# A change to a kernel

A Trainium2 kernel in raw Bass. Each change is traced through the code before it is run; then its result is given, and at the end why.

## The inputs

From the reference program:

~~~python
kernel_name = 'mk_perceiver_d2_seqx_r4_71cb23'
~~~

The reference program's inputs, by name, type and shape:

~~~text
x: float32 [2, 256, 256]
ctx_512: float32 [2, 4096, 128]
L0_xattn_Wq: float32 [256, 256]
L0_xattn_Wkv: float32 [512, 128]
L0_xattn_Wo: float32 [256, 256]
L0_attn_conv_w: float32 [256, 1, 4]
L0_attn_conv_b: float32 [256]
L0_attn_A: float32 [256, 16]
L0_attn_Bp_w: float32 [16, 256]
L0_attn_Bp_b: float32 [16]
L0_attn_Cp_w: float32 [16, 256]
L0_attn_Cp_b: float32 [16]
L0_attn_D: float32 [256]
L0_attn_gate_w: float32 [256, 256]
L0_attn_gate_b: float32 [256]
L0_attn_out_w: float32 [256, 256]
L0_attn_out_b: float32 [256]
L0_attn_ln_g: float32 [256]
L0_attn_ln_b: float32 [256]
L0_ffn_w_freq_real: float32 [256, 256]
L0_ffn_w_freq_imag: float32 [256, 256]
L0_ffn_bias: float32 [256]
L1_xattn_Wq: float32 [256, 256]
L1_xattn_bq: float32 [256]
L1_xattn_Wk: float32 [128, 256]
L1_xattn_bk: float32 [256]
L1_xattn_Wv: float32 [128, 256]
L1_xattn_bv: float32 [256]
L1_attn_wq: float32 [256, 256]
L1_attn_bq: float32 [256]
L1_attn_wk: float32 [256, 256]
L1_attn_bk: float32 [256]
L1_attn_wv: float32 [256, 256]
L1_attn_bv: float32 [256]
L1_attn_wo: float32 [256, 256]
L1_attn_bo: float32 [256]
L1_ffn_W1: float32 [8, 1024, 256]
L1_ffn_W2: float32 [8, 256, 1024]
L1_ffn_Wr: float32 [8, 256]
~~~

## The kernel

This version passes the check below. Parts that the changes do not touch are left out, as marked.

~~~python
from contextlib import ExitStack
import numpy as np
import concourse.bass as bass
from concourse import mybir
F32 = mybir.dt.float32
F32R = mybir.dt.float32r
U32 = mybir.dt.uint32
ALU = mybir.AluOpType
ACT = mybir.ActivationFunctionType
AX = mybir.AxisListType
P = 128
B, L, D = 2, 256, 256
T = B * L
NT = T // P
QT = L // P
KF = D // P
S, LAT = 4096, 128
H, DH = 16, 16
SCALE = DH ** -0.5
EPS = 1e-5
NST, TAPS = 16, 4
E, F = 8, 1024
FT = F // P
TOPU = 5
HU = H * TOPU
GH = 4
NG = B * H // GH
KT = S // P
CK = 1024
NC = S // CK
PK = 512
NPC = B * S // PK
RB = 3 * DH
RS = 2 * RB
VW = GH * (DH + 1)
UNITS = 32
MAX_STEPS = 27
TURN_STEP = 29
PRING = 4
ARENA = 11936
TURNS = {0: 1, 1: 2, 3: 3, 4: 4, 5: 5, 6: 6}
KST, VST = 16 * 2, 16
LOADQ, LOADK = 16 * 6, 16 * 3
VECS = ("L0_attn_conv_b", "L0_attn_D", "L0_attn_gate_b", "L1_xattn_bq", "L1_xattn_bk", "L1_attn_bq", "L1_attn_bk")
PACK = (("L0_attn_gate_w", D), ("L0_attn_out_w", D), ("L0_attn_Bp_w", NST), ("L0_attn_Cp_w", NST), ("L0_attn_Bp_w", NST),
        ("L0_attn_Cp_w", NST), ("L1_xattn_Wq", D), ("L1_xattn_Wk", LAT), ("L1_attn_wq", D), ("L1_attn_wk", D),
        ("L1_attn_wv", D), ("L1_attn_wo", D), ("L1_ffn_Wr", E), ("L0_attn_conv_w", TAPS), ("L0_attn_A", NST))
AS_IS = ("L1_xattn_Wq", "L0_attn_conv_w", "L0_attn_A")
ROWS = ("L0_attn_out_b", "L0_attn_ln_g", "L0_attn_ln_b", "L0_ffn_bias", "L1_xattn_bv", "L1_attn_bv", "L1_attn_bo",
        "L1_attn_bq")
def perceiver(nc, a):
    ctx = ExitStack()
    with ctx:
        def sb(name, shape, dt=F32):
            return ctx.enter_context(nc.sbuf_tensor(name, shape, dt))
        def sem(name):
            return ctx.enter_context(nc.semaphore(name))
        ps = ctx.enter_context(nc.psum_tensor("ps", [P, 8, 512], F32))
        def f32(v):
            return v.bitcast(F32)
        k_stack = sb("k_stack", [P, 2, 2, S], F32R)
        qm_stack = sb("qm_stack", [P, 2, 2, 2 * L], F32R)
        qe_stack = sb("qe_stack", [P, 2, 2, 2 * L], F32R)
        k_hi = sb("k_hi", [P, 2, 2, PK], F32R)
        k_lo = sb("k_lo", [P, 2, 2, PK], F32R)
        xn_hi = sb("xn_hi", [P, KF, T], F32R)[:, :, :]
        xn_lo = sb("xn_lo", [P, KF, T], F32R)[:, :, :]
        nm_t = sb("nm", [P, 8], F32R)
        ident_r = sb("ident_r", [P, P], F32R)
        bc_hl = sb("bc_hl", [64, T], F32R)
        sel_n = sb("sel_n", [64, 2 * NST], F32R)
        nm4 = sb("nm4", [1, L], F32R)
        ones_r = sb("ones_r", [1, P], F32R)
        q_hi = k_stack[:, 1, 0, 0:2 * T].rearrange("p (c t) -> p c t", c=2)
        q_lo = k_stack[:, 1, 0, 2 * T:4 * T].rearrange("p (c t) -> p c t", c=2)
        ident = sb("ident", [P, P])
        X = sb("X", [P, NT, D])
        xn = sb("xn", [P, NT, D])
        xnT = sb("xnT", [P, KF, T])
        stats = sb("stats", [P, NT, 6])
        mv = sb("mv", [P, NT, 2])
        minus_half = sb("minus_half", [P, NT])
        rstd = sb("rstd", [P, NT])
        w_a = sb("w_a", [P, KF, D])
        w_kv = sb("w_kv", [P, 2 * D])
        w_o = sb("w_o", [P, NG // B, D])
        w_all = sb("w_all", [P, KF, sum(n for _, n in PACK)])
        col = [0]
        def packed(*names):
            n = sum(w for _, w in names)
            v = w_all[:, :, col[0]:col[0] + n]
            col[0] += n
            return v
        w_gate, w_out, bc_w, w_q1, w_k1 = (packed(*PACK[i:j]) for i, j in ((0, 1), (1, 2), (2, 6), (6, 7), (7, 8)))
        w5 = [packed(PACK[i]) for i in range(8, 12)]
        w_r, conv_w, a_log = (packed(PACK[i]) for i in range(12, 15))
        bc_b = sb("bc_b", [64, 1])
        vecs = sb("vecs", [P, len(VECS), KF])
        a_dec = sb("a_dec", [P, KF, NST])
# ... lines 100 to 107 left out
        def carve(*shape):
            n = int(np.prod(shape))
            v = arena[:, off[0]:off[0] + n]
            off[0] += n
            assert off[0] <= ARENA, off[0]
            names = "abcd"[:len(shape)]
            if len(shape) == 1:
                return v
            return v.rearrange("p (%s) -> p %s" % (" ".join(names), " ".join(names)),
                               **{c: s for c, s in zip(names[1:], shape[1:])})
        v_grp = carve(2, KT, VW)
        probs = carve(PRING, 512)
        o_raw = carve(NG + 1, L)
        cx = carve(2, PK)
        v_stage = carve(2, NG // B, PK // P, VW)
        mxp = carve(8, NC)
        k_full = o_raw[:, 0:NG, :].rearrange("p g l -> p (g l)").rearrange("p (r k f) -> p r k f", r=2, k=2)
        off[0] = 0
        dft = carve(5, KF, D)
        wf = carve(2, KF, D)
        uf = carve(2, KF, D)
        assert off[0] <= 2 * KT * VW + PRING * 512 + (NG + 1) * L
        off[0] = 2 * KT * VW + PRING * 512 + (NG + 1) * L
        o_sum = carve(2, L)
        o_n = carve(NG, L)
        head_ones_t = sb("head_ones", [P, P])
        head_ones = head_ones_t[:, :]
# ... lines 135 to 186 left out
        w1, w2 = (carve(KF, F), w1_1), (w2_0, w2_1)
        parts6 = k_stack[:, :, :, :].rearrange("p a b k -> p (a b k)")
        def part6(i, par, n):
            lo = (4 * par + i) * KF * F
            return parts6[:, lo:lo + KF * F].rearrange("p (a b) -> p a b", a=n)
        w1_hi, w1_lo = ([part6(i, par, KF) for par in range(2)] for i in (0, 1))
        w2_hi, w2_lo = ([part6(i, par, FT) for par in range(2)] for i in (2, 3))
        stage1 = [v[:, :, :, :].rearrange("p a b k -> p (a b) k") for v in (qm_stack, qe_stack, k_hi, k_lo)]
        h_hi = [stage1[ft // 4][:, ft % 4, :] for ft in range(FT)]
        h_lo = [stage1[2 + ft // 4][:, ft % 4, :] for ft in range(FT)]
# ... lines 197 to 214 left out
        def flat6(v):
            return v.rearrange("p a b -> p (a b)")
        umask3 = sb("umask3", [HU, H, TOPU])
        umask = sb("umask", [HU, 8])
# ... lines 219 to 221 left out
        qd = nc.dram_tensor("q_parts", [2, NG, GH * DH, L], F32, kind="Internal").ap()
        kd = nc.dram_tensor("k_parts", [2, NG, GH * DH, S], F32, kind="Internal").ap()
        vd = nc.dram_tensor("v_parts", [NG, P, KT, VW], F32, kind="Internal").ap()
        sems = {}
        def s(name):
            if name not in sems:
                sems[name] = ctx.enter_context(nc.semaphore(name))
            return sems[name]
        block = ctx.enter_context(nc.Block())
        def scaled_rows(v, n):
            return v.unsqueeze(1).to_broadcast([P, n, D])
        @block.sync
        def _(sp):
# ... lines 235 to 242 left out
            def store_parts(b, nb, n, par):
                sp.wait_ge(s("kl_done"), 2 * n + 2)
                for i, part in enumerate((k_hi, k_lo)):
                    sp.dma_start(kd[i, 4 * b:4 * b + 4, :, bass.ds(nb * PK, PK)].rearrange(
                        "(c g) r k -> (g r) c k", g=2), f32(part[:, par, :, :])).then_inc(s(f"k_out{par}"), 16)
                sp.wait_ge(s("v_done"), 2 * n + 2 + 2)
                sp.dma_start(vd[4 * b:4 * b + 4, :, bass.ds(nb * 4, 4), :].rearrange("g p k v -> p g k v"),
                             v_stage[:, par, :, :, :]).then_inc(s(f"v_out{par}"), 16)
            def load_q(buf, name, g, par):
                for ab in range(2):
                    for blk, hl in enumerate((0, 0, 1)):
                        r = blk * 2 * DH + ab * DH
                        src = qd[hl, bass.ds(g, 1)].rearrange("g (r a d) q -> d (g r) a q", a=2, d=DH)[:, :, ab, :]
                        sp.dma_start(f32(buf[r:r + DH, par, :, ab * L:(ab + 1) * L]), src).then_inc(s(f"{name}{par}"), 16)
            def load_k(g, par, c):
                for blk, hl in enumerate((0, 1, 0)):
                    src = kd[hl, bass.ds(g, 1), :, c * CK:(c + 1) * CK].rearrange("g (r d) k -> d (g r) k", d=2 * DH)
                    sp.dma_start(f32(k_stack[blk * 2 * DH:(blk + 1) * 2 * DH, par, :, c * CK:(c + 1) * CK]), src
                                 ).then_inc(s(f"ks_in{par}{c}"), 16)
            def load_v(g, par):
                sp.dma_start(v_grp[:, par, :, :], vd[bass.ds(g, 1)].rearrange("g p k v -> p (g k) v")
                             ).then_inc(s(f"vs_in{par}"), 16)
            def chunk_traffic(b, nb, par, last=False):
                n = b * NPC // B + nb
                if not last:
                    sp.wait_ge(s("kv_ready"), 4 * n + 4)
                    load_ctx(n + 2, par)
                store_parts(b, nb, n, par)
            for n in range(NPC):
# ... lines 272 to 280 left out
                elif n == 3:
                    sp.wait_ge(s("q_out"), 16 * 2 * B)
                    sp.wait_ge(s("q_zero"), 1)
                    load_q(qm_stack, "qm_in", 0, 0)
                if n in (3, 5, 7, 9):
# ... lines 286 to 289 left out
                elif n == 11:
                    for p2 in range(2):
                        sp.wait_ge(s(f"v_out{p2}"), VST * (NC + 1))
                    sp.wait_ge(s("dft_done"), 1)
                    sp.wait_ge(s("q_zero"), 2)
                    load_q(qe_stack, "qe_in", 0, 0)
                    load_v(0, 0)
                elif n == 12:
# ... lines 298 to 300 left out
            for c in range(2, NC):
                load_k(1, 1, c)
            load_q(qe_stack, "qe_in", 1, 1)
            load_v(1, 1)
            for par in range(2):
                sp.wait_ge(s(f"k_out{par}"), KST * (NPC // 2 + 1))
                sp.wait_ge(s(f"v_out{par}"), VST * (NPC // 2 + 1))
            with sp.Fori(0, NG // 2 - 1) as i:
                for par in range(2):
                    g = i * 2 + par
                    sp.wait_ge(s("mx_ready"), (g + 1) * UNITS)
                    load_q(qm_stack, "qm_in", g + 2, par)
                    for c in range(NC):
                        sp.wait_ge(s("s_ready"), 2 * KT * g + 2 * (KT // NC) * (c + 1))
                        load_k(g + 2, par, c)
                    load_q(qe_stack, "qe_in", g + 2, par)
                    sp.wait_ge(s("pv_done"), KT * (g + 1) + 2)
                    load_v(g + 2, par)
# ... lines 319 to 325 left out
            def load_w1(e, par):
                sp.dma_start(w1[par].unsqueeze(1), a["w1T"][bass.ds(e, 1)].rearrange("e (c p) f -> p e c f", p=P)
                             ).then_inc(s(f"w1_in{par}"), 16)
            def load_w2(e, par):
                sp.dma_start(w2[par].unsqueeze(1), a["w2T"][bass.ds(e, 1)].rearrange("e (c p) d -> p e c d", p=P)
                             ).then_inc(s(f"w2_in{par}"), 16)
# ... lines 332 to 350 left out
            def step(ins):
                steps[0] += 1
                ins.then_inc(s("pool_step"), 1)
                pool.wait_ge(s("pool_step"), steps[0])
            def rstd_of(k):
                pool.wait_ge(s("ln_var"), k + 1)
                pool.tensor_tensor(rstd[:, :], mv[:, :, 1], minus_half[:, :], ALU.pow).then_inc(s("ln_rstd"), 1)
            def onezero(view, conds, fill=0.0):
                step(pool.memset(view, 1.0))
                for op, base, pat, mul in conds:
                    step(pool.affine_select(out=view, in_=view, compare_op=op, fill=fill, base=base,
                                            pattern=pat, channel_multiplier=mul))
# ... lines 363 to 412 left out
            def w1_low(e, par):
                pool.wait_ge(s("w1_hi_ready"), e + 1)
                pool.tensor_tensor(flat6(w1_lo[par]), flat6(w1[par]), f32(flat6(w1_hi[par])), ALU.subtract
                                   ).then_inc(s("w1_split"), 1)
            def w2_low(e, par):
                pool.wait_ge(s("w2_hi_ready"), e + 1)
                pool.tensor_tensor(flat6(w2_lo[par]), flat6(w2[par]), f32(flat6(w2_hi[par])), ALU.subtract
                                   ).then_inc(s("w2_split"), 1)
# ... lines 421 to 436 left out
            w2_low(0, 0)
            w1_low(1, 1)
            w2_low(1, 1)
            with pool.Fori(1, E // 2) as i:
                for par in range(2):
                    w1_low(2 * i + par, par)
                    w2_low(2 * i + par, par)
        @block.scalar
        def _(act):
            act.sem_inc(s("v_done"), 2)
            act.sem_inc(s("k_copied"), 2)
            act.sem_inc(s("p_ready"), 2)
            act.sem_inc(s("o_evac"), 1)
            act.sem_inc(s("hs_ready"), 4)
            act.wait_ge(s("x_in"), 16)
            act.dma_start(wf[:, :, :, :], a["freqT"].rearrange("m (c p) n -> p m c n", p=P)).then_inc(s("dft_in"), 16)
            act.dma_start(dft[:, :, :, :], a["dft"].rearrange("m (c p) n -> p m c n", p=P)).then_inc(s("dft_in"), 16)
            def xnT_0(k):
                act.wait_ge(s("ln_tr"), TURNS[k])
                act.activation(xnT[:, 0, :], ps[:, 6, :], ACT.Copy).then_inc(s("lnT_a"), 1)
            def project_out(n, par, turn, more=True):
                act.wait_ge(s(f"k_out{par}"), KST * (turn + 1))
                for k in range(2):
                    act.wait_ge(s("kv_ready"), 4 * n + k + 1)
                    act.activation(k_hi[:, par, k, :], ps[:, 4 + k, :], ACT.Copy)
                    act.activation(k_full[:, par, k, :], ps[:, 4 + k, :], ACT.Copy).then_inc(s("k_copied"), 1)
                act.wait_ge(s(f"v_out{par}"), VST * (turn + 1))
                for k in range(2):
                    act.wait_ge(s("kv_ready"), 4 * n + k + 3)
                    for kk in range(2):
                        dst = v_stage[:, par, :, 2 * k + kk, :].rearrange("p g (j v) -> p g j v", v=DH + 1)
                        src = ps[:, 6 + k, kk * D:(kk + 1) * D].rearrange("p (g j v) -> p g j v", g=4, j=GH)
                        ins = act.activation(dst[:, :, :, 0:DH], src, ACT.Copy)
                    ins.then_inc(s("v_done"), 1)
                    if k == 1 and more:
                        act.dma_start(cx[:, par, :], a["ctxT"][:, bass.ds((n + 2) * PK, PK)]
                                      ).then_inc(s(f"cx_in{par}"), 16)
            act.wait_ge(s("v_ones"), 1)
            for n in range(2):
                project_out(n, n, 0)
            act.wait_ge(s("ln_tr"), 1)
            act.activation(xnT[:, 0, :], ps[:, 2, :], ACT.Copy).then_inc(s("lnT_a"), 1)
            for c in range(KF):
                act.wait_ge(s("q_ready"), c + 1)
                act.activation(q_hi[:, c, :], ps[:, c, :], ACT.Copy).then_inc(s("q_hi_ready"), 1)
            project_out(2, 0, 1)
            act.wait_ge(s("uf_ready"), 1)
            act.activation(uf[:, :, :, :].rearrange("p a b c -> p (a b c)"),
                           ps[:, 0:2, :].rearrange("p a b -> p (a b)"), ACT.Copy).then_inc(s("uf_done"), 1)
            project_out(3, 1, 1)
            with act.Fori(1, NPC // 4 - 1) as i:
                for u4 in range(4):
                    project_out(4 * i + u4, u4 % 2, 2 * i + u4 // 2)
            for n in range(NPC - 4, NPC):
                project_out(n, n % 2, n // 2, more=n + 2 < NPC)
            act.dma_start(w_all[:, :, :], a["packed"].rearrange("(c p) n -> p c n", p=P)).then_inc(s("w_in"), 16)
            act.dma_start(w_v1[:, :], a["wv1"]).then_inc(s("w_in"), 16)
            act.dma_start(bc_b[:, :], a["bc_b"]).then_inc(s("w_in"), 16)
            act.dma_start(vecs[:, :, :], a["vecs"]).then_inc(s("w_in"), 16)
            act.dma_start(rows[:, :, :], a["rows"].unsqueeze(0).to_broadcast([P, len(ROWS), D])
                          ).then_inc(s("w_in"), 16)
            def exp_pass(g, par):
                for st in range(KT):
                    for bk in range(2):
                        act.wait_ge(s("s_ready"), 2 * KT * g + 2 * st + bk + 1)
                        act.wait_ge(s("pv_done"), KT * g + st + 1)
                        act.activation(probs[:, (2 * st + bk) % PRING, :], ps[:, 4 + bk, :], ACT.Exp,
                                       scale=SCALE).then_inc(s("p_ready"), 1)
                    if st == 2:
                        act.wait_ge(s("pv_done"), KT * g + 2)
                        act.activation(o_raw[:, bass.ds(g, 1), :], ps[:, 7 - par, 0:L].unsqueeze(1),
                                       ACT.Copy).then_inc(s("o_evac"), 1)
            act.wait_ge(s("kl_done"), 2 * NPC)
            act.wait_ge(s("pv_zero"), 1)
            with act.Fori(0, NG // 2 - 1) as i:
                for par in range(2):
                    exp_pass(2 * i + par, par)
            for par in range(2):
                exp_pass(NG - 2 + par, par)
            act.wait_ge(s("pv_done"), KT * NG + 2)
            act.activation(o_raw[:, NG, :], ps[:, 7, 0:L], ACT.Copy).then_inc(s("o_evac"), 1)
            act.wait_ge(s("w_in"), 16 * 5)
            act.activation(a_dec[:, :, :], a_log[:, :, :], ACT.Exp).then_inc(s("act_step"), 1)
            act.wait_ge(s("act_step"), 1)
            act.activation(a_dec[:, :, :], a_dec[:, :, :], ACT.Exp, scale=-1.0).then_inc(s("a_dec_ready"), 1)
            xnT_0(1)
            for c in range(KF):
                act.wait_ge(s("conv_ready"), c + 1)
                act.activation(u[:, c, :], conv[:, c, :], ACT.Silu).then_inc(s("u_ready"), 1)
            for c in range(KF):
                act.wait_ge(s("gate_mm"), c + 1)
                act.activation(gate[:, c, :], ps[:, c, :], ACT.Silu, bias=vecs[:, GB, c:c + 1]
                               ).then_inc(s("gate_ready"), 1)
            for n in range(NST):
                act.wait_ge(s("c_ready"), n + 1)
                if n >= 2:
                    act.wait_ge(s("hc_ready"), 2 * (n - 1))
                act.activation(c_bc[:, n % 2, :], ps[:, 2 + n % 2, :], ACT.Copy).then_inc(s("c_bc_ready"), 1)
            xnT_0(3)
            def w1_high(e, par, i):
                act.wait_ge(s(f"w1_in{par}"), 16 * (i + 1))
                act.activation(flat6(w1_hi[par]), flat6(w1[par]), ACT.Copy).then_inc(s("w1_hi_ready"), 1)
            def w2_high(e, par, i):
                act.wait_ge(s(f"w2_in{par}"), 16 * (i + 1))
                act.activation(flat6(w2_hi[par]), flat6(w2[par]), ACT.Copy).then_inc(s("w2_hi_ready"), 1)
            xnT_0(4)
            for c in range(KF):
                act.wait_ge(s("q1_mm"), c + 1)
                act.activation(q1T[:, c, :], ps[:, c, :], ACT.Identity, bias=vecs[:, BQ1, c:c + 1]
                               ).then_inc(s("q1_ready"), 1)
            for b in range(B):
                for un in range(8):
                    k = b * 8 + un
                    act.wait_ge(s("s4_ready"), k + 1)
                    if k >= 2:
                        act.wait_ge(s("av4_done"), k - 1)
                        act.wait_ge(s("p4_summed"), k - 1)
                    act.activation(p4[:, k % 2, :], ps[:, 4 + 2 * (k % 2):6 + 2 * (k % 2), :].rearrange(
                        "p a b -> p (a b)"), ACT.Exp).then_inc(s("p4_ready"), 1)
            xnT_0(5)
            for c in range(KF):
                act.wait_ge(s("qk5_mm"), c + 1)
                ins = act.activation(qT5[:, c, :], ps[:, c, :], ACT.Identity, bias=vecs[:, BQ5, c:c + 1])
            ins.then_inc(s("q5_ready"), 1)
            for c in range(KF):
                act.wait_ge(s("qk5_mm"), c + 3)
                ins = act.activation(kT5[:, c, :], ps[:, 2 + c, :], ACT.Identity, bias=vecs[:, BK5, c:c + 1])
            ins.then_inc(s("k5_ready"), 1)
            w1_high(0, 0, 0)
            for b in range(B):
                act.wait_ge(s("ss5_ready"), b + 1)
                act.wait_ge(s("nm5_ready"), b + 1)
                act.activation(p5[0:HU, b, :], ps[0:HU, 2 + b, 0:L], ACT.Exp, scale=SCALE, bias=c5[0:HU, b, 0:1],
                               accum_out=sum5[0:HU, b:b + 1]).then_inc(s("p5_ready"), 1)
            xnT_0(6)
            w2_high(0, 0, 0)
            act.wait_ge(s("r_ready"), 1)
            act.activation(p6.rearrange("p a b -> p (a b)"), r6.rearrange("p a b -> p (a b)"), ACT.Exp
                           ).then_inc(s("r_exp"), 1)
            def expert(e, between):
                for ft in range(FT):
                    act.wait_ge(s("hm_ready"), FT * e + ft + 1)
                    act.wait_ge(s("h_split"), FT * e + ft + 1)
                    act.activation(h_f[:, ft % 4, :], ps[:, ft % 4, :], ACT.Silu).then_inc(s("hs_ready"), 1)
                    if ft in between:
                        between[ft]()
            def w2_next(e, par, i):
                act.wait_ge(s("y_ready"), e)
                w2_high(e + 1, 1 - par, i)
# ... lines 586 to 593 left out
        def _(pe):
            def mm(out, lhsT, rhs, start=True, stop=True):
                return pe.matmul(out, lhsT, rhs, start=start, stop=stop, skip_group_check=True)
            pe.sem_inc(s("pv_done"), 2)
            def transpose_xn(k, bank=6):
                pe.wait_ge(s("ln_xn"), TURNS[k])
                for c in range(KF):
                    for j in range(NT):
                        ins = pe.transpose(ps[:, bank + c, j * P:(j + 1) * P], xn[:, j, c * P:(c + 1) * P], ident[:, :])
                ins.then_inc(s("ln_tr"), 1)
                pe.wait_ge(s("lnT_a"), TURNS[k])
                pe.wait_ge(s("lnT_d"), TURNS[k])
            def project(par, i, m):
                n = 2 * i + par
                if m == 0:
                    pe.wait_ge(s(f"cx_in{par}"), 16 * (i + 1))
                if m < 2:
                    pe.wait_ge(s("k_copied"), 2 * n + m + 1)
                    ins = mm(ps[:, 4 + m, :], w_kv[:, m * P:(m + 1) * P], cx[:, par, :])
                else:
                    pe.wait_ge(s("v_done"), 2 * n + m - 1)
                    for kk in range(2):
                        t = 2 * (m - 2) + kk
                        ins = mm(ps[:, 4 + m, kk * D:(kk + 1) * D], cx[:, par, t * P:(t + 1) * P], w_kv[:, D:2 * D])
                ins.then_inc(s("kv_ready"), 1)
            pe.wait_ge(s("wkv_in"), 16)
            for n in range(2):
                for m in range(4):
                    project(n, 0, m)
            pe.wait_ge(s("pool_step"), 3)
            transpose_xn(0, 2)
            pe.wait_ge(s("w0_in"), 16)
            for m in range(KF):
                for c in range(KF):
                    ins = mm(ps[:, m, :], w_a[:, c, m * P:(m + 1) * P], xnT[:, c, :], c == 0, c == KF - 1)
                ins.then_inc(s("q_ready"), 1)
            for m in range(4):
                project(0, 1, m)
            pe.wait_ge(s("dft_in"), 32)
            pe.wait_ge(s("q_hi_ready"), KF)
            pe.wait_ge(s("q_lo_ready"), KF)
            terms = (((0, 0), (1, 2)), ((0, 1), (1, 0)))
            for r in range(2):
                for m in range(KF):
                    n = 0
                    for wi, ti in terms[r]:
                        for c in range(KF):
                            ins = mm(ps[:, r, m * D:(m + 1) * D], wf[:, wi, c, m * P:(m + 1) * P], dft[:, ti, c, :],
                                     n == 0, n == 3)
                            n += 1
            ins.then_inc(s("uf_ready"), 1)
            for m in range(4):
                project(1, 1, m)
            pe.wait_ge(s("uf_done"), 1)
            for m in range(KF):
                n = 0
                for r in range(2):
                    for c in range(KF):
                        ins = mm(ps[:, 2, m * D:(m + 1) * D], dft[:, 3 + r, c, m * P:(m + 1) * P], uf[:, r, c, :],
                                 n == 0, n == 3)
                        n += 1
            ins.then_inc(s("m_mm"), 1)
            def max_half(g, par, k):
                un, hf = k // 2, k % 2
                c, j, qt = un // 8, (un % 8) // 2, un % 2
                if k == 0:
                    pe.wait_ge(s(f"qm_in{par}"), LOADQ * grp(g, par))
                if k % 16 == 0:
                    pe.wait_ge(s(f"ks_in{par}{c}"), LOADK * grp(g, par))
                if k == 0 and not (isinstance(g, int) and g == 0):
                    pe.wait_ge(s("nm_row"), g)
                if hf == 0:
                    pe.wait_ge(s("mx_used"), UNITS * g + un + 1)
                q0 = (j % 2) * L + qt * P
                k0 = c * CK + hf * 512
                ins = mm(ps[:, 2 * (un % 2) + hf, :], qm_stack[0:RS, par, j // 2, q0:q0 + P],
                         k_stack[0:RS, par, j // 2, k0:k0 + 512])
                if hf == 1:
                    ins.then_inc(s("mx_ready"), 1)
            def grp(g, par):
                if isinstance(g, int):
                    return g // 2 + 1
                return loads[0]
            loads = [None]
            def max_turn(g):
                pe.wait_ge(s("nm_ready"), g + 1)
                for c in range(8):
                    ins = mm(ps[0:1, c // 4, (c % 4) * P:(c % 4 + 1) * P], nm_t[:, c:c + 1], ident_r[:, :])
                ins.then_inc(s("nmt_ready"), 1)
            def scores(g, par, st, bk):
                if st == 0 and bk == 0:
                    pe.wait_ge(s(f"qe_in{par}"), LOADQ * grp(g, par))
                    pe.wait_ge(s("nm_row"), (g + 1))
                pe.wait_ge(s("p_ready"), 2 * KT * g + 2 * st + bk + 1)
                for ab in range(2):
                    ins = mm(ps[:, 4 + bk, ab * L:(ab + 1) * L],
                             k_stack[0:RS + 1, par, bk, st * P:(st + 1) * P],
                             qe_stack[0:RS + 1, par, bk, ab * L:(ab + 1) * L])
                ins.then_inc(s("s_ready"), 1)
            def values(g, par, st):
                if st == 0:
                    pe.wait_ge(s(f"vs_in{par}"), 16 * grp(g, par))
                    pe.wait_ge(s("o_evac"), g + 1)
                pe.wait_ge(s("p_ready"), 2 * KT * g + 2 * st + 4)
                for j in range(GH):
                    ins = mm(ps[32 * j:32 * j + DH + 1, 6 + par, 0:L],
                             v_grp[:, par, st, j * (DH + 1):(j + 1) * (DH + 1)],
                             probs[:, (2 * st + j // 2) % PRING, (j % 2) * L:(j % 2 + 1) * L], st == 0, st == KT - 1)
                ins.then_inc(s("pv_done"), 1)
            def halves_at(st, slot):
                return [k for k in range(2 * UNITS) if 3 * k * MAX_STEPS // (2 * UNITS) == 3 * st + slot]
            def group_pass(g, par, following, load_now, load_next):
                def max_part(st, slot):
                    if following:
                        loads[0] = load_next
                        for k in halves_at(st, slot):
                            max_half(g + 1, 1 - par, k)
                def scores_part(st, bk):
                    if st + 1 < KT:
                        loads[0] = load_now
                        scores(g, par, st + 1, bk)
                    elif following:
                        loads[0] = load_next
                        scores(g + 1, 1 - par, 0, bk)
                for st in range(KT):
                    scores_part(st, 0)
                    max_part(st, 0)
                    scores_part(st, 1)
                    max_part(st, 1)
                    if following and st == TURN_STEP:
                        max_turn(g + 1)
                    loads[0] = load_now
                    values(g, par, st)
                    max_part(st, 2)
            un = 0
            for n in range(4, NPC):
                for m in range(4):
                    project(n % 2, n // 2, m)
                    if n >= 5 and m >= 1 and un < UNITS:
                        if un == 0:
                            pe.wait_ge(s("m_ready"), 1)
                        max_half(0, 0, 2 * un)
                        max_half(0, 0, 2 * un + 1)
                        un += 1
            max_turn(0)
            pe.wait_ge(s("k_copied"), 2 * NPC + 2)
            pe.wait_ge(s("v_done"), 2 * NPC + 2)
            pe.wait_ge(s("pv_zero"), 1)
            pe.wait_ge(s("ones_rows"), 2)
            for bk in range(2):
                scores(0, 0, 0, bk)
            with pe.Fori(0, NG // 2 - 1) as i:
                group_pass(2 * i, 0, True, i + 1, i + 1)
                group_pass(2 * i + 1, 1, True, i + 1, i + 2)
            group_pass(NG - 2, 0, True, NG // 2, NG // 2)
            group_pass(NG - 1, 1, False, NG // 2, NG // 2)
            pe.wait_ge(s("o_evac"), NG + 2)
            pe.wait_ge(s("masks_ready"), 1)
            for g in range(NG):
                if g >= 2:
                    pe.wait_ge(s("o_norm"), g - 1)
                mm(ps[:, g % 2, 0:L], head_ones, o_raw[:, g + 1, :]).then_inc(s("o_sums"), 1)
            pe.wait_ge(s("wo_in"), 16 * GH)
            for j in range(NT):
                b = j // QT
                pe.wait_ge(s("o_norm"), 4 * (b + 1))
                for g in range(4):
                    ins = mm(ps[:, 2 + j // 2, (j % 2) * D:(j % 2 + 1) * D], o_n[:, 4 * b + g, (j % 2) * P:(j % 2 + 1) * P],
                             w_o[:, g, :], g == 0, g == 3)
            ins.then_inc(s("y1_ready"), 1)
            transpose_xn(1)
            pe.wait_ge(s("w_in"), 16 * 5)
            for m in range(KF):
                for c in range(KF):
                    ins = mm(ps[:, m, :], w_gate[:, c, m * P:(m + 1) * P], xnT[:, c, :], c == 0, c == KF - 1)
                ins.then_inc(s("gate_mm"), 1)
            pe.wait_ge(s("u_ready"), KF)
            for c in range(KF):
                ins = mm(ps[0:64, 2, :], bc_w[:, c, :], u[:, c, :], c == 0, c == KF - 1)
            ins.then_inc(s("bc_mm"), 1)
            pe.wait_ge(s("gate_ready"), KF)
            pe.wait_ge(s("bc_ready"), 1)
            def add_states(n):
                for c in range(KF):
                    k = KF * n + c
                    pe.wait_ge(s("hc_ready"), k + 1)
                    mm(ps[:, 4 + c, :], ident[:, :], hc[:, k % 4, :], n == 0, n == NST - 1).then_inc(s("hc_used"), 1)
            for n in range(NST):
                if n >= 2:
                    pe.wait_ge(s("b_used"), n - 1)
                mm(ps[:, n % 2, :], sel_n[:, n:n + 1].to_broadcast([64, P]), bc_hl[:, :]).then_inc(s("b_ready"), 1)
                if n >= 2:
# ... lines 786 to 818 left out
            for b in range(B):
                pe.wait_ge(s("c4_in"), 32 * (b + 1))
                for un in range(8):
                    k = b * 8 + un
                    qt, c = un // 4, un % 4
                    if k >= 2:
                        pe.wait_ge(s("mx4_used"), k - 1)
                    if b and un < 2:
                        pe.wait_ge(s("p4_ready"), 8 * b)
                    for hf in range(2):
# ... lines 829 to 836 left out
                def scores4(un):
                    k = b * 8 + un
                    if un >= 2:
                        pe.wait_ge(s("p4_ready"), k - 1)
                    for t in range(4):
                        kt = 4 * un + t
                        o = ps[:, 4 + 2 * (k % 2) + t // 2, (t % 2) * L:(t % 2 + 1) * L]
                        mm(o, ctxT[:, kt * P:(kt + 1) * P], qpT[:, b * L:(b + 1) * L], True, False)
                        ins = mm(o, ones_r[:, :], nm4[:, :], False, True)
                    ins.then_inc(s("s4_ready"), 1)
                def values4(un):
                    k = b * 8 + un
                    pe.wait_ge(s("p4_ready"), k + 1)
                    for t in range(4):
                        kt = 4 * un + t
                        ins = mm(ps[:, 0, 0:L], ctxN[:, kt, :], p4[:, k % 2, t * L:(t + 1) * L], kt == 0, kt == KT - 1)
                    ins.then_inc(s("av4_done"), 1)
# ... lines 854 to 945 left out
            with pe.Fori(0, E // 2) as i:
                for par in range(2):
# ... lines 948 to 959 left out
                    for ft in range(FT):
                        pe.wait_ge(s("h_split"), FT * e + ft + 1 + 4)
                        for j in range(NT):
                            n = 0
                            for v, w in ((h_hi, w2_hi), (h_hi, w2_lo), (h_lo, w2_hi)):
                                ins = mm(ps[:, 4 + j, 0:D], v[ft][:, j * P:(j + 1) * P], w[par][:, ft, :],
                                         ft == 0 and n == 0, ft == FT - 1 and n == 2)
                                n += 1
                    ins.then_inc(s("y_ready"), 1)
        @block.vector
        def _(dve):
            steps = [0]
            def step(ins):
                steps[0] += 1
                ins.then_inc(s("dve_step"), 1)
                dve.wait_ge(s("dve_step"), steps[0])
            dve.sem_inc(s("mx_used"), 2)
            dve.sem_inc(s("y_used"), NT)
            dve.sem_inc(s("h_split"), 4)
            def tiles(bank):
                return ps[:, bank:bank + 2, :].rearrange("p a (b d) -> p (a b) d", d=D)
            def layernorm(k, src, transposed=True):
                for j in range(NT):
                    ins = dve.bn_stats(stats[:, j, :], src[:, j, :])
                step(ins)
                for j in range(NT):
                    ins = dve.bn_aggr(mv[:, j, :], stats[:, j, :])
                step(ins)
                dve.tensor_scalar(mv[:, :, 1], mv[:, :, 1], EPS, None, ALU.add).then_inc(s("ln_var"), 1)
                dve.wait_ge(s("ln_rstd"), k + 1)
                for j in range(NT):
                    ins = dve.tensor_scalar(xn[:, j, :], src[:, j, :], mv[:, j, 0:1], rstd[:, j:j + 1],
                                            ALU.subtract, ALU.mult)
                if not transposed:
                    step(ins)
                    return
                ins.then_inc(s("ln_xn"), 1)
            def xnT_1(k):
                dve.wait_ge(s("ln_tr"), TURNS[k])
                dve.tensor_copy(xnT[:, 1, :], ps[:, 7, :]).then_inc(s("lnT_d"), 1)
            dve.memset(v_stage, 1.0).then_inc(s("v_ones"), 1)
            dve.wait_ge(s("x_in"), 16)
            layernorm(0, X)
            dve.memset(f32(qm_stack[:, :, :, :]), 0.0).then_inc(s("q_zero"), 1)
            dve.wait_ge(s("ln_tr"), 1)
            dve.tensor_copy(xnT[:, 1, :], ps[:, 3, :]).then_inc(s("lnT_d"), 1)
            for c in range(KF):
                dve.wait_ge(s("q_hi_ready"), c + 1)
                dve.tensor_tensor(q_lo[:, c, :], ps[:, c, :], f32(q_hi[:, c, :]), ALU.subtract
                                  ).then_inc(s("q_lo_ready"), 1)
            dve.memset(f32(qe_stack[:, :, :, :]), 0.0).then_inc(s("q_zero"), 1)
            dve.memset(w_o[:, :, :], 0.0).then_inc(s("wo_zero"), 1)
            dve.memset(f32(k_stack[RS:RS + 1, 0, :, :]), 1.0).then_inc(s("ones_rows"), 1)
            dve.wait_ge(s("q_out"), 16 * 2 * B)
            dve.memset(f32(k_stack[RS:RS + 1, 1, :, :]), 1.0).then_inc(s("ones_rows"), 1)
            dve.wait_ge(s("m_mm"), 1)
            dve.tensor_copy(m_dft[:, :, :].rearrange("p a b -> p (a b)"), ps[:, 2, :]).then_inc(s("m_ready"), 1)
            dve.wait_ge(s("m_ready"), 1)
            dve.sem_inc(s("dft_done"), 1)
            def max_pass(g, par):
                for un in range(UNITS):
                    c, j, qt = un // 8, (un % 8) // 2, un % 2
                    dve.wait_ge(s("mx_ready"), UNITS * g + un + 1)
                    dve.tensor_reduce(mxp[:, 2 * j + qt, c:c + 1],
                                      ps[:, 2 * (un % 2):2 * (un % 2) + 2, :].rearrange("p a b -> p (a b)"),
                                      AX.X, ALU.max).then_inc(s("mx_used"), 1)
                dve.wait_ge(s("mx_used"), UNITS * (g + 1) + 2)
                dve.tensor_reduce(nm_t[:, :], mxp, AX.X, ALU.max, negate=True).then_inc(s("nm_ready"), 1)
                dve.wait_ge(s("nmt_ready"), g + 1)
                dve.tensor_copy(qe_stack[RS:RS + 1, par, :, :], ps[0:1, 0:2, :]).then_inc(s("nm_row"), 1)
            dve.wait_ge(s("q_zero"), 2)
            max_pass(0, 0)
            dve.wait_ge(s("v_done"), 2 * NPC + 2)
            dve.memset(ps[:, 6:8, 0:L], 0.0).then_inc(s("pv_zero"), 1)
            with dve.Fori(0, NG // 2 - 1) as i:
                for par in range(2):
                    max_pass(2 * i + par + 1, 1 - par)
            max_pass(NG - 1, 1)
            for g in range(NG):
                dve.wait_ge(s("o_sums"), g + 1)
                step(dve.reciprocal(o_sum[:, g % 2, :], ps[:, g % 2, 0:L]))
                dve.tensor_tensor(o_n[:, g, :], o_raw[:, g + 1, :], o_sum[:, g % 2, :], ALU.mult
                                  ).then_inc(s("o_norm"), 1)
            dve.wait_ge(s("y1_ready"), 1)
            step(dve.tensor_tensor(X[:, :, :], X[:, :, :], tiles(2), ALU.add))
            layernorm(1, X)
            for c in range(KF):
                step(dve.memset(xpad[:, c, :, 0:TAPS - 1], 0.0))
            dve.wait_ge(s("ln_tr"), 2)
            xnT_1(1)
            dve.wait_ge(s("lnT_d"), 2)
            dve.wait_ge(s("lnT_a"), 2)
            dve.wait_ge(s("w_in"), 16 * 5)
            for c in range(KF):
                step(dve.tensor_copy(xpad[:, c, :, TAPS - 1:], xnT[:, c, :].rearrange("p (b l) -> p b l", b=B)))
                cv = conv[:, c, :].rearrange("p (b l) -> p b l", b=B)
                step(dve.tensor_scalar(cv, xpad[:, c, :, 0:L], conv_w[:, c, 0:1], vecs[:, CB, c:c + 1],
                                       ALU.mult, ALU.add))
                for t in range(1, TAPS):
                    ins = dve.scalar_tensor_tensor(cv, xpad[:, c, :, t:t + L], conv_w[:, c, t:t + 1], cv,
                                                   ALU.mult, ALU.add)
                    if t < TAPS - 1:
                        step(ins)
                ins.then_inc(s("conv_ready"), 1)
            dve.wait_ge(s("bc_mm"), 1)
            step(dve.tensor_scalar(bcf[0:64, :], ps[0:64, 2, :], bc_b[:, 0:1], None, ALU.add))
            step(dve.tensor_copy(bc_hl[:, :], bcf[0:64, :]))
            dve.tensor_tensor(bc_hl[32:64, :], bcf[32:64, :], f32(bc_hl[32:64, :]), ALU.subtract
                              ).then_inc(s("bc_ready"), 1)
            dve.wait_ge(s("u_ready"), KF)
            dve.wait_ge(s("a_dec_ready"), 1)
            k = 0
            for n in range(NST):
                dve.wait_ge(s("b_ready"), n + 1)
                if n >= 2:
                    dve.wait_ge(s("h_ready"), KF * (n - 1))
                for c in range(KF):
                    ins = dve.tensor_tensor(b_in[:, 2 * (n % 2) + c, :], u[:, c, :], ps[:, n % 2, :], ALU.mult)
                    if c == KF - 1:
                        ins.then_inc(s("b_used"), 1)
                dve.wait_ge(s("b_used"), n + 1)
                for c in range(KF):
                    if k >= 4:
                        dve.wait_ge(s("hc_ready"), k - 3)
                    for b in range(B):
                        ins = dve.tensor_tensor_scan(h_st[:, k % 4, b * L:(b + 1) * L],
                                                     a_dec[:, c, n:n + 1].to_broadcast([P, L]),
                                                     b_in[:, 2 * (n % 2) + c, b * L:(b + 1) * L], 0.0, ALU.mult, ALU.add)
                    ins.then_inc(s("h_ready"), 1)
                    k += 1
            dve.wait_ge(s("h_ready"), k)
# ... lines 1091 to 1104 left out
            def add_rows(i):
                step(dve.tensor_tensor(X[:, :, :], X[:, :, :], scaled_rows(rows[:, i, :], NT), ALU.add))
# ... lines 1107 to 1255 left out
_LAYOUT = {
# ... lines 1257 to 1266 left out
def dft_tables():
    k = np.arange(D)
    w = 2 * np.pi * ((k[:, None] * k[None, :]) % D) / D
    c, sn = np.cos(w), np.sin(w)
    return np.stack([c, sn, -sn, c / D, sn / D]).astype(np.float32)
def kernel(**inputs):
    import concourse.bacc as _bacc
# ... lines 1274 to 1288 left out
    for name, v in arrays.items():
        a[name[3:]] = nc.dram_tensor(name, v.shape, mybir.dt.from_np(v.dtype), kind="ExternalInput").ap()
    a["out"] = nc.dram_tensor("out", (T, D), F32, kind="ExternalOutput").ap()
    perceiver(nc, a)
    r = _run(nc, [arrays], core_ids=[0])
    return r.results[0]["out"].reshape(B, L, D)
~~~

## The check

Each version is built for the chip and then run in the instruction-level simulator with its race detector on. The run must end, and the outputs must be finite and agree with the reference within bounds. A version can fail by a data race, a semaphore race, a deadlock, NaN or inf, wrong values, a read of memory that it has not written, or a refusal by the build. The simulator fills memory that was never written with NaN and refuses most reads of bytes that still belong to an earlier tile.

## Change 1, to the kernel above

~~~diff
--- before.py
+++ after.py
@@ -34,8 +34,8 @@
 RS = 2 * RB
 VW = GH * (DH + 1)
 UNITS = 32
-MAX_STEPS = 27
-TURN_STEP = 29
+MAX_SLOTS = 84
+TURN_SLOT = 29, 1
 PRING = 4
 ARENA = 11936
 TURNS = {0: 1, 1: 2, 3: 3, 4: 4, 5: 5, 6: 6}
@@ -495,24 +495,31 @@
             act.dma_start(vecs[:, :, :], a["vecs"]).then_inc(s("w_in"), 16)
             act.dma_start(rows[:, :, :], a["rows"].unsqueeze(0).to_broadcast([P, len(ROWS), D])
                           ).then_inc(s("w_in"), 16)
-            def exp_pass(g, par):
+            def max_row(g, par):
+                act.wait_ge(s("nmt_ready"), g + 1)
+                act.activation(qe_stack[RS:RS + 1, par, 1, :], ps[0:1, 1, :], ACT.Copy).then_inc(s("nm_row_b"), 1)
+            def exp_pass(g, par, following=True):
                 for st in range(KT):
                     for bk in range(2):
                         act.wait_ge(s("s_ready"), 2 * KT * g + 2 * st + bk + 1)
                         act.wait_ge(s("pv_done"), KT * g + st + 1)
                         act.activation(probs[:, (2 * st + bk) % PRING, :], ps[:, 4 + bk, :], ACT.Exp,
                                        scale=SCALE).then_inc(s("p_ready"), 1)
+                    if st == TURN_SLOT[0] and following:
+                        max_row(g + 1, 1 - par)
                     if st == 2:
                         act.wait_ge(s("pv_done"), KT * g + 2)
                         act.activation(o_raw[:, bass.ds(g, 1), :], ps[:, 7 - par, 0:L].unsqueeze(1),
                                        ACT.Copy).then_inc(s("o_evac"), 1)
+            act.wait_ge(s("q_zero"), 2)
+            max_row(0, 0)
             act.wait_ge(s("kl_done"), 2 * NPC)
             act.wait_ge(s("pv_zero"), 1)
             with act.Fori(0, NG // 2 - 1) as i:
                 for par in range(2):
                     exp_pass(2 * i + par, par)
             for par in range(2):
-                exp_pass(NG - 2 + par, par)
+                exp_pass(NG - 2 + par, par, par == 0)
             act.wait_ge(s("pv_done"), KT * NG + 2)
             act.activation(o_raw[:, NG, :], ps[:, 7, 0:L], ACT.Copy).then_inc(s("o_evac"), 1)
             act.wait_ge(s("w_in"), 16 * 5)
@@ -662,6 +669,7 @@
                     pe.wait_ge(s(f"ks_in{par}{c}"), LOADK * grp(g, par))
                 if k == 0 and not (isinstance(g, int) and g == 0):
                     pe.wait_ge(s("nm_row"), g)
+                    pe.wait_ge(s("nm_row_b"), g)
                 if hf == 0:
                     pe.wait_ge(s("mx_used"), UNITS * g + un + 1)
                 q0 = (j % 2) * L + qt * P
@@ -684,12 +692,11 @@
                 if st == 0 and bk == 0:
                     pe.wait_ge(s(f"qe_in{par}"), LOADQ * grp(g, par))
                     pe.wait_ge(s("nm_row"), (g + 1))
+                if st == 0 and bk == 1:
+                    pe.wait_ge(s("nm_row_b"), g + 1)
                 pe.wait_ge(s("p_ready"), 2 * KT * g + 2 * st + bk + 1)
-                for ab in range(2):
-                    ins = mm(ps[:, 4 + bk, ab * L:(ab + 1) * L],
-                             k_stack[0:RS + 1, par, bk, st * P:(st + 1) * P],
-                             qe_stack[0:RS + 1, par, bk, ab * L:(ab + 1) * L])
-                ins.then_inc(s("s_ready"), 1)
+                mm(ps[:, 4 + bk, :], k_stack[0:RS + 1, par, bk, st * P:(st + 1) * P], qe_stack[0:RS + 1, par, bk, :]
+                   ).then_inc(s("s_ready"), 1)
             def values(g, par, st):
                 if st == 0:
                     pe.wait_ge(s(f"vs_in{par}"), 16 * grp(g, par))
@@ -701,13 +708,15 @@
                              probs[:, (2 * st + j // 2) % PRING, (j % 2) * L:(j % 2 + 1) * L], st == 0, st == KT - 1)
                 ins.then_inc(s("pv_done"), 1)
             def halves_at(st, slot):
-                return [k for k in range(2 * UNITS) if 3 * k * MAX_STEPS // (2 * UNITS) == 3 * st + slot]
+                return [k for k in range(2 * UNITS) if k * MAX_SLOTS // (2 * UNITS) == 3 * st + slot]
             def group_pass(g, par, following, load_now, load_next):
                 def max_part(st, slot):
                     if following:
                         loads[0] = load_next
                         for k in halves_at(st, slot):
                             max_half(g + 1, 1 - par, k)
+                        if (st, slot) == TURN_SLOT:
+                            max_turn(g + 1)
                 def scores_part(st, bk):
                     if st + 1 < KT:
                         loads[0] = load_now
@@ -720,8 +729,6 @@
                     max_part(st, 0)
                     scores_part(st, 1)
                     max_part(st, 1)
-                    if following and st == TURN_STEP:
-                        max_turn(g + 1)
                     loads[0] = load_now
                     values(g, par, st)
                     max_part(st, 2)
@@ -1026,7 +1033,7 @@
                 dve.wait_ge(s("mx_used"), UNITS * (g + 1) + 2)
                 dve.tensor_reduce(nm_t[:, :], mxp, AX.X, ALU.max, negate=True).then_inc(s("nm_ready"), 1)
                 dve.wait_ge(s("nmt_ready"), g + 1)
-                dve.tensor_copy(qe_stack[RS:RS + 1, par, :, :], ps[0:1, 0:2, :]).then_inc(s("nm_row"), 1)
+                dve.tensor_copy(qe_stack[RS:RS + 1, par, 0, :], ps[0:1, 0, :]).then_inc(s("nm_row"), 1)
             dve.wait_ge(s("q_zero"), 2)
             max_pass(0, 0)
             dve.wait_ge(s("v_done"), 2 * NPC + 2)
~~~

### Trace

1. The hunks in order.
   - Constants: `MAX_SLOTS = 84` and `TURN_SLOT = 29, 1` replace the two step constants.
   - ACT: new `max_row` copies `ps[0:1, 1, :]` (bank 1) to `qe_stack[RS:RS + 1, par, 1, :]` and increments new semaphore `nm_row_b`. It is called once as `max_row(0, 0)` and inside `exp_pass` at st 29.
   - PE `max_half`: an added wait on `nm_row_b`.
   - PE `scores`: an added wait for bk 1, and two 256-column matmuls merged into one of 512.
   - PE `halves_at`: 84 slots. `max_turn` moves into `max_part`.
   - DVE `max_pass`: its copy shrinks to bank 0 and index 0 of the row.

2. Legality of the new ACT copy. RS = 2*48 = 96, so the output is partition 96, one partition, 512 F32R elements; the input is partition 0 of PSUM bank 1, 512 fp32. The Trainium skill's PSUM page lets ScalarE read PSUM, and the output is in SBUF. ACT already produces F32R elsewhere (`q_hi`, `k_hi`), and a start at 96 is a quadrant start. Shapes match: [1, 512] to [1, 512]. Nothing here gives the build a reason to refuse.

3. Is the row content the same? `max_turn` writes column c to bank c // 4 at (c % 4)*128. `mxp` index is 2*j + qt, so c 0..3 is j 0,1 (bk 0) and c 4..7 is j 2,3 (bk 1). The old copy sent bank 0 to index 0 and bank 1 to index 1. DVE now does the first and ACT the second, so the union is identical and every byte of the row still has a writer.

4. Merged matmul. Old: columns ab*256..+256 with the same lhsT `k_stack[0:RS + 1, par, bk, st*128..]`, each with start and stop true. New: output 512 fp32 = 2048 bytes, exactly bank 4+bk, moving 512 F32R columns. `max_half` already runs a 512-column F32R matmul. The column results are independent of the split. `s_ready` still gets one increment per (st, bk), so 64 per group, and SP's `2 * KT * g + 2 * (KT // NC) * (c + 1)` still counts right.

5. Slot schedule. Halves k run 0..63. k=0 gives 0; k=16 gives 21 (st 7, slot 0); k=32 gives 42 (st 14, slot 0); k=63 gives 5292//64 = 82 (st 27, slot 1). All 64 halves land in slots 0..82, each exactly once and in order, before the turn at 3*29+1 = 88. None is dropped. The turn is called after `scores_part(29, 1)`, the place where the old code called it, and only when `following`.

6. Can ACT waiting inside `exp_pass` hang PE? At st 29 ACT issues both exps, then waits `nmt_ready` >= g+2. PE at its step 29 issues scores(30, bk), which wait `p_ready` 64g+61+bk; with the initial 2, that needs 64g+59+bk exps, the last being index 58+bk, i.e. st 29 bank bk. These come before ACT's new wait in program order, so both are met. PE then reaches `max_turn(g + 1)`, waiting `nm_ready` g+2. DVE supplies it from `mx_ready` alone, and all halves were issued by step 27; their `mx_used` waits are met by DVE too. Then `nmt_ready` arrives. The exps of st 29 wait `pv_done` 32g+30, real 32g+28, hence values through st 27, issued before. No cycle closes.

7. The first call. `max_row(0, 0)` follows all `project_out` calls and DMA issues on ACT. PE reaches `max_turn(0)` after its n = 4..15 loop; units are issued for n >= 5 and m >= 1, 33 places for 32 units, so all are issued. That loop needs `k_copied` and `v_done`, incremented by ACT earlier in its queue. DVE's `max_pass(0, 0)` needs `m_ready` and `q_zero` work that does not come from `max_row`. ACT's later `kl_done` and `pv_zero` waits have moved after it; DVE's `pv_zero` memset needs `v_done` 34, already given by `project_out`. The producer of `kl_done` is in left-out lines, but the printed consumers give no link back to `nm_row_b`.

8. Initialisation race: DVE's memset of `qe_stack` covers partition 96. ACT waits `q_zero` 2; the two increments come from DVE alone, qm first, qe second, on a strict FIFO queue, so 2 includes the qe memset. The load of `qe_stack` by SP covers rows r = blk*32+ab*16, at most 95, so it is disjoint from row 96.

9. Is bank 1 overwritten before ACT has read it? After a turn, PE's next bank 0/1 writer is `max_half` k=0 of the next group. For group G it waits `nm_row` >= G and `nm_row_b` >= G, and groups 0..G-1 give exactly G increments on each. In the first Fori trip, g+1 = 1 is an expression, so the wait is emitted with 1. The last is G = 7 with 7. Closed by the added line `pe.wait_ge(s("nm_row_b"), g)`. After group 7, banks 0/1 are next written by the `head_ones` matmuls behind `o_evac` NG+2 = 10 (1 + 8 + 1), whose last increment is on ACT after every `max_row`; DVE's bank 0 copy was waited for by scores(7).

10. Bank conflicts while both copies run: ACT reads bank 1 and DVE reads bank 0, and the PSUM page makes separate banks safe. PE is meanwhile in banks 4 to 7, with no halves left in that pass. DVE's later reduces of banks 0,1 follow a `mx_ready` that PE raises only after the `nm_row_b` wait.

11. Row reuse. `max_row` for group g+2 writes parity par while group g's scores once read it. Its turn is in pass g+1, after all scores of g on PE; matmuls complete in program order by the TensorE page, so `nmt_ready` implies those reads ended. Readers: scores bk 0 waits `nm_row` g+1, bk 1 waits `nm_row_b` g+1 at st 0, and later steps follow on the same queue. Each half of the row is guarded by its own writer's semaphore.

12. Counts at the end. ACT calls: group 0, then 1..6 from the loop, then 7 from `exp_pass(6, 0, True)`; `exp_pass(7, 1, False)` skips. Total 8 matches eight turns and eight DVE copies. `nm_row_b` is raised only by ACT and `nm_row` only by DVE, so no wait has mixed increments. One more semaphore is added; the total cannot be formed from the printed lines.

13. Weighing: no fault was found. The riskiest access is ACT's read of bank 1 against the next group's halves, closed by the wait on `nm_row_b` at k == 0; the riskiest wait is `nmt_ready` inside `exp_pass`, closed by step 6. The forecast is a pass.

Verdict before the run: it passes the check (chance of passing: 92 in 100).

### Result

The version passed the check.

## Why change 1 passed

A near version failed with a data race:

~~~text
RaceCondition: Single-core race (core 0)
READ(qe_stack) without proper synchronization with prior op WRITE(qe_stack) which is Activation instruction #154, but this READ is only synchronized with Activation instructions through #148.
Prior Instruction I-1057 : ACT Activation wait:S[nmt_ready]>=1 out=[dt.float32r@qe_stack_set+197120:[[2048, 1], [1, 512]]] in=[dt.float32@ps_set+512:[[4096, 1], [1, 512]], 0, 1, 0] func=ActivationFunctionType.Copy  update:S[nm_row_b]++1
[cut]
~~~

From that version to this one:

~~~diff
--- before.py
+++ after.py
@@ -35,6 +35,6 @@
 VW = GH * (DH + 1)
 UNITS = 32
-MAX_SLOTS = 88
-TURN_SLOT = 30, 1
+MAX_SLOTS = 84
+TURN_SLOT = 29, 1
 PRING = 4
 ARENA = 11936
@@ -693,4 +693,6 @@
                     pe.wait_ge(s(f"qe_in{par}"), LOADQ * grp(g, par))
                     pe.wait_ge(s("nm_row"), (g + 1))
+                if st == 0 and bk == 1:
+                    pe.wait_ge(s("nm_row_b"), g + 1)
                 pe.wait_ge(s("p_ready"), 2 * KT * g + 2 * st + bk + 1)
                 mm(ps[:, 4 + bk, :], k_stack[0:RS + 1, par, bk, st * P:(st + 1) * P], qe_stack[0:RS + 1, par, bk, :]
~~~

The easiest place to break is the split row. ACT now writes `qe_stack[RS:RS + 1, par, 1, :]`, and DVE writes only index 0, so `nm_row` no longer covers what bk 1 reads. This version waits `nm_row_b` at g + 1 when `st == 0 and bk == 1`; later bk 1 reads follow on the same PE queue.

The near version lacks that wait. Its message names the ACT copy I-1057, waiting `nmt_ready`>=1, so the write is `max_row(0, 0)`; offset 197120 = 96*2048 + 512 is partition 96, par 0, bk 1. The reader is not printed and is likely `scores(0, 0, 0, 1)`.

The only other wait there that ACT's later work could satisfy is `p_ready` >= 2, and `act.sem_inc(s("p_ready"), 2)` meets it at the start. For later groups it asks 64g + 2, which needs all 64g exps of earlier groups; the last of these follow the copy in ACT's strict FIFO queue. So, by the code, group 0 is the exposed one; not run separately.

Bank 1 is kept for ACT's read by `pe.wait_ge(s("nm_row_b"), g)` in `max_half`. In the original kernel one DVE copy wrote both halves, and the `nm_row` wait covered them. The deciding rule comes from code and message: each reader waits for its own half's writer.

The trace in hindsight. Step 11 decided it: bk 1 waits on `nm_row_b`, so each half is guarded by its own writer's semaphore, and the near version's race shows what happens without that line. Step 9 rightly closed the reuse of bank 1. Recounted: half 63 falls in slot 82, the turn in slot 88, there are 33 places for 32 units, and eight `max_row` calls. Step 11 did not notice that `p_ready` already orders the later groups, leaving group 0 as the exposed case. Step 7 rested partly on the left-out producer of `kl_done`, and step 12 could not total the semaphores; the pass settles both for this check. Timing on a chip was not run.

To carry over. When one copy that feeds a reader is split between two engines, check that every reader of each half waits on that half's writer, and test the first trip separately, since an initial credit such as the 2 on `p_ready` can remove the order that later trips get.
